# A change to a kernel

A Trainium2 kernel in Tile. Each change is traced through the code before it is run; then its result is given, and at the end why.

## The inputs

The reference program's inputs, by name, type and shape:

~~~text
x: float32 [8, 2048, 128]
adj: int32 [2048, 2048]
L0_gnn_W: float32 [128, 128]
L0_gnn_a: float32 [256, 1]
L0_gnn_node_weights: float32 [2048]
L0_gnn_node_bias: float32 [2048]
L0_gnn_ln_gamma: float32 [128]
L0_gnn_ln_beta: float32 [128]
L1_gnn_W_q: float32 [128, 128]
L1_gnn_W_k: float32 [128, 128]
L1_gnn_W_v: float32 [128, 128]
L1_gnn_W_o: float32 [128, 128]
L1_gnn_b_o: float32 [128]
L2_gnn_W_self: float32 [128, 128]
L2_gnn_b_self: float32 [128]
L2_gnn_W_neigh: float32 [128, 128]
L2_gnn_b_neigh: float32 [128]
L3_gnn_W: float32 [128, 128]
L3_gnn_a: float32 [256, 1]
~~~

## The kernel

This version passes the check below. Parts that the changes do not touch are left out, as marked.

~~~python
import math
from contextlib import ExitStack
import concourse.bass as bass
import concourse.tile as tile
from concourse import mybir
from concourse.masks import make_identity
from concourse._compat import with_exitstack
F32 = mybir.dt.float32
BF16 = mybir.dt.bfloat16
FP8 = mybir.dt.float8e4
I8 = mybir.dt.int8
I32 = mybir.dt.int32
# ... lines 13 to 15 left out
P = 128
EPS = 1e-5
ALPHA = 0.2
BIG = float(2.0**127)
HIGHEST = 3.0e38
UP = float(2.0**80)
NH = 4
HD = 32
@with_exitstack
def gnn_kernel(
    ctx: ExitStack,
    tc: tile.TileContext,
    x: bass.AP,
    adj: bass.AP,
    W0: bass.AP,
    a0: bass.AP,
    node_w: bass.AP,
    node_b: bass.AP,
    ln_g: bass.AP,
    ln_b: bass.AP,
    W_q: bass.AP,
    W_k: bass.AP,
    W_v: bass.AP,
    W_o: bass.AP,
    b_o: bass.AP,
    W_self: bass.AP,
    b_self: bass.AP,
    W_neigh: bass.AP,
    b_neigh: bass.AP,
    W3: bass.AP,
    a3: bass.AP,
    out: bass.AP,
):
    nc = tc.nc
    B, N, F = x.shape
    T = N // P
    G = T // 4
    assert F == P and N == 2048
    def pool(name, bufs, **kw):
        return ctx.enter_context(tc.tile_pool(name=name, bufs=bufs, **kw))
    const = pool("const", 1)
    xp = pool("xp", 12)
# ... lines 58 to 64 stand in the diff
    mtp = pool("mtp", 3)
    bp = pool("bp", 1)
    h0p = pool("h0p", 1)
    sp2 = pool("sp2", 1)
    hp3 = pool("hp3", 4)
    cp = pool("cp", 6)
    gp = pool("gp", 5)
    abp = pool("abp", 2)
    hpp = pool("hpp", 1)
    sm = pool("sm", 3)
# ... lines 75 to 81 stand in the diff
    count = [0]
    def new(pool_, tag, s, shape, dt=F32):
        count[0] += 1
# ... lines 85 to 92 stand in the diff
        return t.rearrange("p k f -> p (k f)")
    def bc_last(ap, n):
        return ap.unsqueeze(2).to_broadcast([ap.shape[0], ap.shape[1], n])
    def bc_mid(ap, n):
        return ap.unsqueeze(1).to_broadcast([ap.shape[0], n, ap.shape[1]])
    def x_chunk(b, g):
        return x[b, g * 512 : (g + 1) * 512, :].rearrange("(t p) f -> p t f", p=P)
    xs = {}
    def load_x(b):
        ts = []
        for g in range(G):
            t = new(xp, "x", "x", (P, 4, F))
            nc.sync.dma_start(out=t, in_=x_chunk(b, g))
            ts.append(t)
        xs[b].extend(ts)
# ... lines 108 to 111 left out
    stack = const.tile([P, HD], F32, name="stack")
    nc.vector.tensor_reduce(
        stack, ident.rearrange("p (g d) -> p d g", g=4), AX.X, ALU.add
# ... lines 115 to 138 left out
    nc.vector.tensor_scalar(bo1, bo1, -1.0, None, ALU.add)
# ... lines 140 to 146 left out
    pcol = psum1("pcol", (P, NR))
# ... lines 148 to 150 left out
    nc.vector.tensor_scalar(nw1, cols[:, 0:T], 1.0, None, ALU.add)
# ... lines 152 to 155 left out
    pw3 = psum1("pw3", (P, P))
# ... lines 157 to 159 left out
    pwa = psum1("pwa", (P, 2))
    nc.tensor.matmul(pwa, w3, a12_3, start=True, stop=True)
    nc.vector.tensor_copy(wa3, pwa)
    GROUPS = [(0, 3), (3, 3), (6, 3), (9, 3), (12, 2), (14, 2)]
    pm_all = [dr.tile([P, N], I8, tag=f"pm{it}", name=f"pm_all{it}") for it in range(T)]
    mt_all = [dr.tile([P, T, 512], FP8, tag=f"mt{g}", name=f"mt_all{g}") for g in range(G)]
    mg_all = [
        dr.tile([P, T, n * P], FP8, tag=f"mg{k}", name=f"mg_all{k}")
        for k, (_, n) in enumerate(GROUPS)
    ]
    dv_all = [dr.tile([P, 512], F32, tag=f"dv{g}", name=f"dv_all{g}") for g in range(G)]
    hb_all = [dr.tile([P, 4, P], F32, tag=f"hb{g}", name=f"hb_all{g}") for g in range(G)]
    class Steps(list):
        def add(self, weight, *fns):
            self.append((weight, fns))
        def skewed(self, n, stages, weight):
            for step in range(n + len(stages) - 1):
                fns = [
                    (lambda f=stages[s], i=step - s: f(i))
                    for s in reversed(range(len(stages)))
                    if 0 <= step - s < n
                ]
                self.add(weight * max(len(fns) / len(stages), 0.5), *fns)
# ... lines 183 to 191 stand in the diff
        done = 0.0
        k = 0
        for w, fns in a:
            out.add(w, *fns)
            done += w
            gone = sum(v for v, _ in b[:k])
            while k < len(b) and gone / wb < done / wa / share:
                out.add(*((b[k][0],) + tuple(b[k][1])))
                gone += b[k][0]
                k += 1
        for w, fns in b[k:]:
            out.add(w, *fns)
        return out
    def norm_stages(src, dst, relu=False):
        st = {}
        def stats(g):
            s = small("ln_s", (P, 4, 6))
            mv = small("ln_mv", (P, 4, 2))
            t = src(g)
# ... lines 211 to 214 left out
            ve = small("ln_ve", (P, 4))
            nc.vector.tensor_scalar(ve, mv[:, :, 1], EPS, None, ALU.add)
            st[g] = (mv, ve)
        def root(g):
            mv, ve = st[g]
            r = small("ln_r", (P, 4))
            nc.gpsimd.tensor_tensor(r, ve, neg_half[:, 0:4], ALU.pow)
            st[g] = (mv, r)
        def apply(g):
            mv, r = st.pop(g)
            t, d = src(g), dst(g)
            for k in range(4):
                nc.vector.tensor_scalar(
                    d[:, k, :], t[:, k, :], mv[:, k, 0:1], r[:, k : k + 1],
                    ALU.subtract, ALU.mult,
                )
        def shift(g):
            mv, r = st[g]
            m = small("ln_m", (P, 4))
            nc.vector.scalar_tensor_tensor(m, mv[:, :, 0], -1.0, r, ALU.mult, ALU.mult)
            st[g] = (m, r)
        def apply_relu(g):
            m, r = st.pop(g)
            t, d = src(g), dst(g)
            for k in range(4):
                nc.scalar.activation(
# ... lines 241 to 251 stand in the diff
            nc.tensor.matmul(pt[:, k, :], srcT[:, k * P : (k + 1) * P], w, start=True, stop=True)
        return pt
    def along_free(col, pt):
        for k in range(col.shape[1]):
            nc.tensor.transpose(pt[:, k, :], col[:, k : k + 1].to_broadcast([P, P]), ident)
    def gat_scores(st, g, hT, a12):
        if g == 0:
            st["s1"] = small("s1", (P, T))
            st["s2"] = small("s2", (P, T))
            st["s2a"] = small("s2a", (P, T))
            st["s2n"] = small("s2n", (P, T))
        c = slice(4 * g, 4 * g + 4)
# ... lines 264 to 279 stand in the diff
        pm = new(mg, "pm", "pmg", (P, N), I8)
        nc.sync.dma_start(out=pm, in_=pm_all[it])
        dump = new(op, "dump", "dump", (P, N), BF16)
        nc.vector.tensor_tensor_reduce(
            dump, st["s2b"], pm, UP, HIGHEST, ALU.add, ALU.min, st["mn"][:, it : it + 1]
        )
    def gat_loop(st, finish, maxima):
        steps = Steps()
        gr = {}
        def fetch(k):
            i0, n = GROUPS[k]
            gr[k] = {"mt": [], "e": {}}
        def fetch_mask(k, half):
            i0, n = GROUPS[k]
            t = new(mtp, "mt", "mg", (P, 8, n * P), FP8)
            nc.sync.dma_start(out=t, in_=mg_all[k][:, half * 8 : half * 8 + 8, :])
            gr[k]["mt"].append(t)
        def maximum(k, q):
            i0, n = GROUPS[k]
            if maxima and q < n:
                gat_maximum(st, i0 + q)
        def shifts(k):
            i0, n = GROUPS[k]
            s1 = st["s1"][:, i0 : i0 + n]
            u = small("gu", (P, 3))[:, 0:n]
            nc.vector.tensor_tensor(u, s1, st["mn"][:, i0 : i0 + n], ALU.subtract)
            m = small("gm", (P, 3))[:, 0:n]
            nc.vector.scalar_tensor_tensor(m, u, ALPHA, u, ALU.mult, ALU.max)
            ca = small("ca", (P, 3))[:, 0:n]
            nc.vector.tensor_tensor(ca, s1, m, ALU.subtract)
            cb = small("cb", (P, 3))[:, 0:n]
            nc.vector.scalar_tensor_tensor(cb, s1, ALPHA, m, ALU.mult, ALU.subtract)
            gr[k]["ca"], gr[k]["cb"] = ca, cb
        def spread(k, c):
            n = GROUPS[k][1]
# ... lines 315 to 321 stand in the diff
                return []
            return [
                [lambda: fetch(k), lambda: maximum(k, 0)],
                [lambda: fetch_mask(k, 0), lambda: maximum(k, 1)],
                [lambda: maximum(k, 2)],
                [lambda: shifts(k)],
                [lambda: spread(k, "a")],
                [lambda: spread(k, "b")],
            ]
        def low(k, jp):
            n = GROUPS[k][1]
# ... lines 333 to 336 left out
            for c in range(2):
                j = 2 * jp + c
                nc.scalar.activation(
                    e[:, c, :], gr[k]["b"], AF.Identity, bias=st["s2a"][:, j : j + 1]
                )
        def high(k, jp):
            e = gr[k]["e"][jp]
            for c in range(2):
                j = 2 * jp + c
                nc.vector.scalar_tensor_tensor(
                    e[:, c, :], gr[k]["a"], st["s2"][:, j : j + 1], e[:, c, :], ALU.add, ALU.max
# ... lines 348 to 351 left out
        def masked(k, jp):
            e = gr[k]["e"][jp]
            mt = gr[k]["mt"][jp // 4][:, (2 * jp) % 8 : (2 * jp) % 8 + 2, :]
            nc.vector.scalar_tensor_tensor(e, mt, BIG, e, ALU.mult, ALU.min)
        def product(k, jp):
            n = GROUPS[k][1]
            if jp == 0:
                gr[k]["acc"] = new(psg, "g", "gacc", (P, n, P + 1))
            e = gr[k]["e"].pop(jp)
            for c in range(2):
                j = 2 * jp + c
                for q in range(n):
                    nc.tensor.matmul(
                        gr[k]["acc"][:, q, :],
                        e[:, c, q * P : (q + 1) * P],
                        st["haug"][:, j, :],
# ... lines 368 to 371 left out
        def ended(k, jp):
            if jp != T // 2 - 1:
                return
            i0, n = GROUPS[k]
            acc = gr[k]["acc"]
            rec = small("grec", (P, 3))[:, 0:n]
            nc.vector.reciprocal(rec, acc[:, :, P])
            finish(i0, n, acc, rec)
            del gr[k]
        for fns in ahead(0):
            steps.add(2.0, *fns)
        items = []
        for k in range(len(GROUPS)):
# ... lines 385 to 387 left out
        for step in range(len(items) + len(stages) - 1):
            fns = []
            if step < len(items) and items[step]:
                k, jp = items[step]
                if jp == 0:
                    nxt = ahead(k + 1)
                if 0 < jp <= len(nxt):
                    fns += nxt[jp - 1]
            for s in reversed(range(len(stages))):
                if 0 <= step - s < len(items) and items[step - s]:
                    fns.append(lambda f=stages[s], a=items[step - s]: f(*a))
            steps.add(2.6, *fns)
        return steps
    def layer0_ahead(b):
        st, h, hT, h2T = {}, {}, {}, {}
# ... lines 403 to 405 left out
        def weigh(g):
            for k in range(4):
                t = 4 * g + k
                nc.gpsimd.tensor_scalar(
                    h[g][:, k, :], h[g][:, k, :], nw1[:, t : t + 1], nb[:, t : t + 1],
                    ALU.mult, ALU.add,
                )
        def turned(g):
            hT[g] = chunk("h0T")
            turn(h.pop(g), hT[g])
        def project(g):
            if g == 0:
# ... lines 418 to 424 stand in the diff
            nc.gpsimd.tensor_tensor(hv(g), hv(g), bc_mid(gam, 4), ALU.mult)
        def shift(g):
            nc.gpsimd.tensor_tensor(hv(g), hv(g), bc_mid(bet, 4), ALU.add)
        def turned2(g):
            h2T[g] = chunk("h0nT")
            turn(hv(g), h2T[g])
        steps = Steps()
        steps.skewed(
            G,
            [load]
            + norm_stages(lambda g: h[g], lambda g: h[g], relu=True)
            + [weigh, turned, project]
            + norm_stages(hv, hv)
            + [scale, shift, turned2, lambda g: gat_scores(st, g, h2T.pop(g), a12_0)],
            1.0,
        )
        return st, steps
    def layer0_maxima(st):
        steps = Steps()
        st["mn"] = None
        for g in range(G):
            steps.add(1.0, lambda g=g: gat_rows(st, g))
# ... lines 447 to 453 stand in the diff
            ex = new(hpp, "ex", "ex", (P, 3, P))
            for q in range(n):
                nc.vector.scalar_tensor_tensor(
                    hq[:, q, :], acc[:, q, 0:P], rec[:, q : q + 1], st["haug"][:, i0 + q, 0:P],
                    ALU.mult, ALU.add,
                )
            nc.scalar.activation(ex[:, 0:n, :], hq[:, 0:n, :], AF.Exp)
            for q in range(n):
# ... lines 462 to 468 stand in the diff
        h, hT = {}, {}
        qd = [new(dr2, f"qd{g}", "qd", (P, 512)) for g in range(G)]
        kd = [new(dr2, f"kd{g}", "kd", (P, 512)) for g in range(G)]
        vd = [new(dr2, f"vd{g}", "vd", (NH, P, 4, HD)) for g in range(G)]
        attn[b] = (qd, kd, vd)
        ready[b] = 0
        def hdst(g):
            if g not in h:
                h[g] = new(hp3, "h", "h", (P, 4, P))
            return h[g]
        def turned(g):
            hT[g] = chunk("h1T")
            turn(h.pop(g), hT[g], AF.Relu)
            nc.gpsimd.tensor_tensor(xb[g], xb[g], bc_mid(bo1, 4), ALU.add)
# ... lines 483 to 508 stand in the diff
            norm_stages(lambda g: xb[g], hdst) + [turned, project, project_v],
            1.0,
        )
        return steps
    def layer2(b):
        xb = xs[b]
        st, h = {}, {}
        hd = [new(dr2, f"hd{g}", "hd", (P, 512)) for g in range(G)]
        def hdst(g):
            if g not in h:
                h[g] = new(hp3, "h", "h", (P, 4, P))
            return h[g]
        def part0(g):
# ... lines 522 to 529 stand in the diff
                h[g], h[g], 0.0, st["hm"][:, 4 * g : 4 * g + 4, 0, :], ALU.max, ALU.subtract
            )
        def part1(g):
            nc.scalar.copy(st["hm"][:, 4 * g : 4 * g + 4, 1, :], h[g])
        def rest1(g):
            nc.vector.tensor_tensor(
                st["hm"][:, 4 * g : 4 * g + 4, 2, :], h[g],
# ... lines 537 to 539 left out
        steps = Steps()
        steps.skewed(
            G,
            norm_stages(lambda g: xb[g], hdst) + [part0, rest0, part1, rest1],
            4.0,
        )
        def fetch(g, half):
            t = new(mtp, "mt", "mt", (P, 8, 512), FP8)
            nc.sync.dma_start(out=t, in_=mt_all[g][:, half * 8 : half * 8 + 8, :])
            st["mt", g, half] = t
        def gather(g, q):
            if q == 0:
                st["pa"] = new(psg, "g", "pagg", (P, 512))
            for j in range(2 * q, 2 * q + 2):
                for s in range(3):
                    nc.tensor.matmul(
                        st["pa"],
                        st["hm"][:, j, s, :],
                        st["mt", g, j // 8][:, j % 8, :],
# ... lines 559 to 562 left out
        def mean(g):
            dv = chunk("dv")
            nc.sync.dma_start(out=dv, in_=dv_all[g])
            st["hT"] = chunk("h2T")
            nc.sync.dma_start(out=st["hT"], in_=hd[g])
            st["ag"] = chunk("agT")
            nc.vector.tensor_tensor(st["ag"], st["pa"], dv, ALU.mult)
        def combine(g):
            pt = psum1("pn")
            for k in range(4):
                c = slice(k * P, (k + 1) * P)
                nc.tensor.matmul(pt[:, k, :], st["hT"][:, c], wself, start=True, stop=False)
# ... lines 575 to 584 stand in the diff
            for q in range(8):
                fns = []
                if q == 1:
                    fns.append(lambda g=g: fetch(g, 1))
                if q == 4 and g + 1 < G:
                    fns.append(lambda g=g: fetch(g + 1, 0))
                if q == 2 and g:
                    fns.append(lambda g=g: combine(g - 1))
                fns.append(lambda g=g, q=q: gather(g, q))
                agg.add(0.3, *fns)
            agg.add(0.3, lambda g=g: mean(g))
        agg.add(1.0, lambda: combine(G - 1))
        return steps, agg
    def layer3(b):
        xb = xs[b]
        st, h, hT = {}, {}, {}
# ... lines 601 to 603 left out
            return h[g]
        def turned(g):
            hT[g] = chunk("h3T")
            turn(h.pop(g), hT[g], AF.Relu)
        def project(g):
            if g == 0:
# ... lines 610 to 616 stand in the diff
            norm_stages(lambda g: xb[g], hdst)
            + [turned, project, lambda g: gat_scores(st, g, hT.pop(g), wa3)],
            1.0,
        )
        for g in range(G):
            pre.add(1.0, lambda g=g: gat_rows(st, g))
        def finish(i0, n, acc, rec):
            for q in range(n):
                it = i0 + q
                xg = xb[it // 4][:, it % 4, :]
                nc.vector.scalar_tensor_tensor(
                    xg, acc[:, q, 0:P], rec[:, q : q + 1], xg, ALU.mult, ALU.add
                )
                if it % 4 == 3:
                    g = it // 4
                    nc.sync.dma_start(
                        out=out[b, g * 512 : (g + 1) * 512, :].rearrange("(t p) f -> p t f", p=P),
                        in_=xb[g],
                    )
        return pre, gat_loop(st, finish, True)
    pending = []
    ks_t, vv_t, masks = {}, {}, {}
    def heads(b, hh):
        assert ready[b] == G
        qd, kd, vd = attn[b]
        r = slice(hh * HD, (hh + 1) * HD)
        k = new(kp, "ks", "ks", (P, 512))
        v = new(kp, "vv", "vv", (P, T, HD))
        for g in range(G):
            nc.sync.dma_start(out=k[g * HD : (g + 1) * HD, :], in_=kd[g][r, :])
            nc.sync.dma_start(out=v[:, 4 * g : 4 * g + 4, :], in_=vd[g][hh])
        ks_t[b, hh], vv_t[b, hh] = k, v
    def queries(b, ib, hh):
        t = new(qp, "qr", "qr", (P, 256))
        src = attn[b][0][ib // 2][hh * HD : (hh + 1) * HD, (ib % 2) * 256 : (ib % 2) * 256 + 256]
        for g in range(4):
            nc.sync.dma_start(out=t[g * HD : (g + 1) * HD, :], in_=src)
        return t
    def mask_rows(b, it):
        t = new(mp, "pm", "pm", (P, N), I8)
        nc.sync.dma_start(out=t, in_=pm_all[it])
# ... lines 658 to 698 stand in the diff
            pair["acc"] = new(psa, "acc", "acc", (P, 2, 256))
        for g in range(4):
            j = 4 * w + g
# ... lines 702 to 708 stand in the diff
            )
    def finished(blk):
        pair, ib, b, ao = blk["pair"], blk["ib"], blk["b"], blk["ao"]
        p = blk["hh"] // 2
        def copy():
            ao[p] = new(op, f"oT{p}", "oT", (P, 512))
            nc.scalar.copy(ao[p], flat(pair["acc"]))
            if p == 1:
                ao["rec"] = new(op, "rec", "rec", (P, 2, P))
                nc.vector.reciprocal(
                    ao["rec"].rearrange("p t (h d) -> p t h d", h=NH),
# ... lines 720 to 726 stand in the diff
                    stack,
                    ao[h // 2][:, (h % 2) * 256 : (h % 2) * 256 + 256],
                    start=True,
                    stop=True,
                )
            for t in range(2):
                nc.tensor.transpose(
                    ao["ps"][:, 1, t * P : (t + 1) * P],
# ... lines 735 to 741 stand in the diff
            nc.vector.tensor_tensor(ao["T"], ao["ps"][:, 0, :], rT, ALU.mult)
        def back():
            pw = psum1("pwo", (P, 2, P))
            for t in range(2):
                nc.tensor.matmul(
                    pw[:, t, :], ao["T"][:, t * P : (t + 1) * P], wo, start=True, stop=True
# ... lines 748 to 758 stand in the diff
            if n < len(blocks):
                b, ib, hh = blocks[n]
                blk.update(b=b, ib=ib, hh=hh)
                if n == 0:
                    for t in range(2):
                        mask_rows(0, t)
                    heads(0, 0)
                    state["ahead"] = queries(b, ib, hh)
                blk["q"] = state["ahead"]
                blk["mn"] = small("amn", (P, 2))
                if hh % 2 == 0:
                    state["pair"] = {}
                blk["pair"] = state["pair"]
                if hh == 0:
                    state["ao"] = {"sum": small("asum", (P, 2, NH))}
                blk["ao"] = state["ao"]
            else:
                blk["none"] = True
            state["new"] = blk
        def prefetch():
            if n + 1 < len(blocks):
                b, ib, hh = blocks[n + 1]
                if (b, hh) not in ks_t:
                    heads(b, hh)
                state["ahead"] = queries(b, ib, hh)
                if hh in (2, 3) and (ib < N // 256 - 1 or b + 1 < B):
                    b2, i2 = (b, ib + 1) if ib < N // 256 - 1 else (b + 1, 0)
                    mask_rows(b2, 2 * i2 + hh - 2)
        def real(k):
            return state[k] is not None and "none" not in state[k]
        def sub(t, s):
            def go():
# ... lines 791 to 825 stand in the diff
    def mask_steps():
        steps = Steps()
        st = {}
# ... lines 829 to 846 stand in the diff
                dst = st["m"][:, g * 8 : (g + 1) * 8, c : c + P]
                if g == 0:
# ... lines 849 to 863 stand in the diff
            cnt = const.tile([P, T], F32, name="cnt")
            nc.vector.tensor_scalar(cnt, nsum, -1.0 / 64.0, float(N), ALU.mult, ALU.add)
            has = const.tile([P, T], F32, name="has")
            nc.vector.tensor_scalar(has, cnt, 0.0, None, ALU.is_gt)
            deg = const.tile([P, T], F32, name="deg")
            nc.vector.tensor_scalar(deg, cnt, 1.0, None, ALU.max)
            dinv = const.tile([P, T], F32, name="dinv")
            nc.vector.reciprocal(dinv, deg)
            for g in range(G):
                pt = psum1("pdv")
                along_free(dinv[:, 4 * g : 4 * g + 4], pt)
                dv = chunk("dvs")
                nc.scalar.copy(dv, flat(pt))
                nc.sync.dma_start(out=dv_all[g], in_=dv)
                hb = new(hp3, "h", "hbs", (P, 4, P))
                for k in range(4):
                    nc.vector.scalar_tensor_tensor(
                        hb[:, k, :], bneigh, has[:, 4 * g + k : 4 * g + k + 1], bself,
                        ALU.mult, ALU.add,
                    )
# ... lines 884 to 889 stand in the diff
        mybir.EngineType.Activation,
        mybir.EngineType.Pool,
    }
    with tc.manual_schedule(engines=ENGINES):
# ... lines 894 to 927 stand in the diff
            if b >= 1:
                pre2, agg = layer2(b - 1)
                side.extend(pre2)
                pre3, loop3 = layer3(b - 1)
            else:
# ... lines 933 to 938 stand in the diff
                side.extend(merged(agg, top) if agg else top)
                side.add(0.0, lambda b=b: load_x(b + 1))
                loop0 = layer0_loop(b + 1, sts[b + 1])
                side.extend(merged(loop0, pre3) if pre3 else loop0)
                tail = before_attention(b + 1)
                if 0 < b < B - 2:
                    sts[b + 2], pre0 = layer0_ahead(b + 2)
                    tail.extend(pre0)
                if loop3:
                    side.extend(merged(loop3, tail, 0.7))
                else:
                    side.extend(tail)
            else:
                side.extend(agg + pre3 + loop3)
            if b == 0:
                work(side, per - SUB - 2)
                sts[2], side = layer0_ahead(2)
            work(side, (b + 1) * per + LAG if b + 1 < B else len(mains))
# ... lines 957 to 964 stand in the diff
    "L0_gnn_W",
    "L0_gnn_a",
    "L0_gnn_node_weights",
    "L0_gnn_node_bias",
    "L0_gnn_ln_gamma",
    "L0_gnn_ln_beta",
# ... lines 971 to 983 left out
def kernel(**inputs):
# ... lines 985 to 991 left out
    for name in _INS:
        a = _np.ascontiguousarray(inputs[name])
        arrays[f"in_{name}_dram"] = a
        args.append(
            nc.dram_tensor(
                f"in_{name}_dram", a.shape, _mybir.dt.from_np(a.dtype), kind="ExternalInput"
            ).ap()
        )
    for i, (shape, dtype) in enumerate(_OUTS):
        dt = _mybir.dt.from_np(_np.dtype(dtype))
        args.append(nc.dram_tensor(f"out_{i}_dram", shape, dt, kind="ExternalOutput").ap())
# ... lines 1003 to 1007 left out
~~~

## The check

Each version is built for the chip and then run in the instruction-level simulator with its race detector on. The run must end, and the outputs must be finite and agree with the reference within bounds. A version can fail by a data race, a semaphore race, a deadlock, NaN or inf, wrong values, a read of memory that it has not written, or a refusal by the build. The simulator fills memory that was never written with NaN and refuses most reads of bytes that still belong to an earlier tile. Tile gives a tile its slot at its first write; tiles of one tag take their slots in the order in which the code first writes them, while other ready work may be reordered; a deadlock over slots is found when the kernel is built.

## Change 1, to the kernel above

~~~diff
--- before.py
+++ after.py
@@ -58,7 +58,7 @@
     kp = pool("kp", 5)
     qp = pool("qp", 2)
     ep = pool("ep", 4)
-    tp = pool("tp", 5)
+    tp = pool("tp", 2)
     op = pool("op", 1)
     mp = pool("mp", 4)
     mg = pool("mg", 2)
@@ -75,7 +75,7 @@
     sl = pool("sl", 8)
     dr = pool("dr", 1, space=bass.MemoryType.DRAM)
     dr2 = pool("dr2", 2, space=bass.MemoryType.DRAM)
-    ps4 = pool("ps4", 1, space=bass.MemoryType.PSUM)
+    ps2 = pool("ps2", 2, space=bass.MemoryType.PSUM)
     ps1 = pool("ps1", 2, space=bass.MemoryType.PSUM)
     psa = pool("psa", 1, space=bass.MemoryType.PSUM)
     psg = pool("psg", 1, space=bass.MemoryType.PSUM)
@@ -85,8 +85,20 @@
         return pool_.tile(list(shape), dt, tag=tag, name=f"{s}_{count[0]}")
     def small(s, shape, dt=F32):
         return new(sl if s.startswith("ln_") else sm, s, s, shape, dt)
+    unread = []
     def psum1(s, shape=(P, 4, P), dt=F32):
+        while len(unread) > 1:
+            unread.pop(0)[0]()
         return new(ps1, "ps1", s, shape, dt)
+    def later(f):
+        unread.append([f])
+        return unread[-1]
+    def settle(item=None):
+        for u in [u for u in unread if item is None or u is item]:
+            unread.remove(u)
+            u[0]()
+    def psum2(s, shape=(P, 8, P), dt=F32):
+        return new(ps2, "ps2", s, shape, dt)
     def chunk(s):
         return new(cp, "c", s, (P, 512))
     def flat(t):
@@ -183,9 +195,12 @@
         @property
         def weight(self):
             return sum(w for w, _ in self)
-    def run(fns):
-        for f in fns:
-            f()
+    def run(steps):
+        for _, fns in steps:
+            settle()
+            for f in fns:
+                f()
+        settle()
     def merged(a, b, share=1.0):
         out = Steps()
         wa, wb = a.weight, b.weight
@@ -241,11 +256,15 @@
                     d[:, k, :], t[:, k, :], AF.Relu, bias=m[:, k : k + 1], scale=r[:, k : k + 1]
                 )
         return [stats, root, shift, apply_relu] if relu else [stats, root, apply]
-    def turn(src, dst, func=AF.Copy):
+    def turn(src, dst, func=AF.Copy, to=None):
         pt = psum1("ptr")
         for k in range(4):
             nc.tensor.transpose(pt[:, k, :], src[:, k, 0:P], ident)
-        nc.scalar.activation(dst, flat(pt), func)
+        def read():
+            nc.scalar.activation(dst, flat(pt), func)
+            if to is not None:
+                nc.sync.dma_start(out=to, in_=dst)
+        later(read)
     def rows_times(srcT, w, name):
         pt = psum1(name)
         for k in range(4):
@@ -264,16 +283,18 @@
         pc = psum1("psc", (P, 4, 2))
         for k in range(4):
             nc.tensor.matmul(pc[:, k, :], hT[:, k * P : (k + 1) * P], a12, start=True, stop=True)
-        nc.vector.tensor_copy(st["s1"][:, c], pc[:, :, 0])
-        nc.vector.tensor_copy(st["s2"][:, c], pc[:, :, 1])
-        nc.vector.tensor_scalar(st["s2a"][:, c], st["s2"][:, c], ALPHA, None, ALU.mult)
-        nc.vector.tensor_scalar(st["s2n"][:, c], st["s2"][:, c], -1.0 / UP, None, ALU.mult)
+        def read():
+            nc.vector.tensor_copy(st["s1"][:, c], pc[:, :, 0])
+            nc.vector.tensor_copy(st["s2"][:, c], pc[:, :, 1])
+            nc.vector.tensor_scalar(st["s2a"][:, c], st["s2"][:, c], ALPHA, None, ALU.mult)
+            nc.vector.tensor_scalar(st["s2n"][:, c], st["s2"][:, c], -1.0 / UP, None, ALU.mult)
+        later(read)
     def gat_rows(st, g):
         if g == 0:
             st["s2b"] = new(sp2, "s2b", "s2b", (P, N))
         pt = psum1("ps2b")
         along_free(st["s2n"][:, 4 * g : 4 * g + 4], pt)
-        nc.scalar.copy(st["s2b"][:, g * 512 : (g + 1) * 512], flat(pt))
+        later(lambda: nc.scalar.copy(st["s2b"][:, g * 512 : (g + 1) * 512], flat(pt)))
     def gat_maximum(st, it):
         if st.get("mn") is None:
             st["mn"] = small("mn", (P, T))
@@ -315,7 +336,7 @@
             pt = psum1("pab", (P, n, P))
             along_free(gr[k]["c" + c], pt)
             t = new(abp, c, c, (P, n * P))
-            nc.scalar.copy(t, flat(pt))
+            later(lambda: nc.scalar.copy(t, flat(pt)))
             gr[k][c] = t
         def ahead(k):
             if k >= len(GROUPS):
@@ -418,7 +439,7 @@
                 st["haug"] = new(h0p, "h0", "haug", (P, T, P + 1))
                 nc.gpsimd.memset(st["haug"][:, :, P : P + 1], 1.0)
             pt = rows_times(hT.pop(g), w0, "ph")
-            nc.scalar.copy(st["haug"][:, 4 * g : 4 * g + 4, 0:P], pt)
+            later(lambda: nc.scalar.copy(st["haug"][:, 4 * g : 4 * g + 4, 0:P], pt))
         def hv(g):
             return st["haug"][:, 4 * g : 4 * g + 4, 0:P]
         def scale(g):
@@ -447,7 +468,7 @@
         for it in range(T):
             steps.add(1.0, lambda it=it: gat_maximum(st, it))
         return steps
-    def layer0_loop(b, st):
+    def layer0_loop(b, st, maxima=False):
         xb = xs[b]
         def finish(i0, n, acc, rec):
             hq = new(hpp, "hp", "hp", (P, 3, P))
@@ -462,7 +483,7 @@
                 xg = xb[(i0 + q) // 4][:, (i0 + q) % 4, :]
                 nc.vector.scalar_tensor_tensor(xg, ex[:, q, :], 1.0, xg, ALU.min, ALU.add)
                 nc.vector.scalar_tensor_tensor(xg, hq[:, q, :], 0.0, xg, ALU.max, ALU.add)
-        return gat_loop(st, finish, False)
+        return gat_loop(st, finish, maxima)
     attn, ready = {}, {}
     def before_attention(b):
         xb = xs[b]
@@ -483,26 +504,32 @@
         def project(g):
             pq = psum1("pq", (P, 512))
             nc.tensor.matmul(pq, wq, hT[g], start=True, stop=True)
-            qs = chunk("qs")
-            nc.scalar.activation(qs, pq, AF.Copy, scale=-1.0 / (math.sqrt(HD) * UP))
-            nc.sync.dma_start(out=qd[g], in_=qs)
+            def read_q():
+                qs = chunk("qs")
+                nc.scalar.activation(qs, pq, AF.Copy, scale=-1.0 / (math.sqrt(HD) * UP))
+                nc.sync.dma_start(out=qd[g], in_=qs)
+            later(read_q)
             pk = psum1("pk", (P, 512))
             nc.tensor.matmul(pk, wk, hT[g], start=True, stop=True)
-            kc = chunk("kc")
-            nc.scalar.copy(kc, pk)
-            nc.sync.dma_start(out=kd[g], in_=kc)
+            def read_k():
+                kc = chunk("kc")
+                nc.scalar.copy(kc, pk)
+                nc.sync.dma_start(out=kd[g], in_=kc)
+            later(read_k)
         def project_v(g):
             pv = rows_times(hT.pop(g), wv, "pv")
-            vc = chunk("vc")
-            nc.scalar.copy(
-                vc.rearrange("p (h k d) -> p h k d", h=NH, k=4),
-                pv.rearrange("p k (h d) -> p h k d", h=NH),
-            )
-            nc.sync.dma_start(
-                out=vd[g].rearrange("h p k d -> p h (k d)"),
-                in_=vc.rearrange("p (h c) -> p h c", h=NH),
-            )
-            ready[b] += 1
+            def read_v():
+                vc = chunk("vc")
+                nc.scalar.copy(
+                    vc.rearrange("p (h k d) -> p h k d", h=NH, k=4),
+                    pv.rearrange("p k (h d) -> p h k d", h=NH),
+                )
+                nc.sync.dma_start(
+                    out=vd[g].rearrange("h p k d -> p h (k d)"),
+                    in_=vc.rearrange("p (h c) -> p h c", h=NH),
+                )
+                ready[b] += 1
+            later(read_v)
         steps = Steps()
         steps.skewed(
             G,
@@ -522,8 +549,7 @@
             if g == 0:
                 st["hm"] = new(bp, "big", "hm", (P, T, 3, P), BF16)
             t = chunk("h2T")
-            turn(h[g], t, AF.Relu)
-            nc.sync.dma_start(out=hd[g], in_=t)
+            turn(h[g], t, AF.Relu, hd[g])
             nc.scalar.activation(st["hm"][:, 4 * g : 4 * g + 4, 0, :], h[g], AF.Relu)
         def rest0(g):
             nc.vector.scalar_tensor_tensor(
@@ -575,10 +601,12 @@
                 nc.tensor.matmul(pt[:, k, :], st["ag"][:, c], wneigh, start=False, stop=True)
             hb = chunk("hb")
             nc.sync.dma_start(out=hb, in_=flat(hb_all[g]))
-            y = chunk("y")
-            nc.vector.tensor_tensor(y, flat(pt), hb, ALU.add)
-            xg = flat(xb[g])
-            nc.vector.scalar_tensor_tensor(xg, y, 0.0, xg, ALU.max, ALU.add)
+            def read():
+                y = chunk("y")
+                nc.vector.tensor_tensor(y, flat(pt), hb, ALU.add)
+                xg = flat(xb[g])
+                nc.vector.scalar_tensor_tensor(xg, y, 0.0, xg, ALU.max, ALU.add)
+            later(read)
         agg = Steps()
         agg.add(0.3, lambda: fetch(0, 0))
         for g in range(G):
@@ -610,7 +638,7 @@
                 st["haug"] = new(bp, "big", "haug", (P, T, P + 1))
                 nc.gpsimd.memset(st["haug"][:, :, P : P + 1], 1.0)
             pt = rows_times(hT[g], w3T, "ph3")
-            nc.scalar.copy(st["haug"][:, 4 * g : 4 * g + 4, 0:P], pt)
+            later(lambda: nc.scalar.copy(st["haug"][:, 4 * g : 4 * g + 4, 0:P], pt))
         pre = Steps()
         pre.skewed(
             G,
@@ -658,41 +686,44 @@
         masks[b, it] = t
     def scores(blk, t):
         b, hh = blk["b"], blk["hh"]
-        sc = new(ps4, "ps4", "sc", (P, N))
+        blk["sc"] = [psum2("sc", (P, 1024)) for _ in range(2)]
         for g in range(4):
             r = slice(g * HD, (g + 1) * HD)
             nc.tensor.matmul(
-                sc[:, g * 512 : (g + 1) * 512],
+                blk["sc"][g // 2][:, (g % 2) * 512 : (g % 2 + 1) * 512],
                 blk["q"][r, t * P : (t + 1) * P],
                 ks_t[b, hh][r, :],
                 start=True,
                 stop=True,
             )
-        blk["sc"] = sc
     def masked_scores(blk, t):
         b = blk["b"]
         e = new(ep, "e", "e", (P, N))
-        nc.vector.tensor_tensor_reduce(
-            e, blk["sc"], masks[b, 2 * blk["ib"] + t], UP, HIGHEST, ALU.add, ALU.min,
-            blk["mn"][:, t : t + 1],
-        )
+        pm = masks[b, 2 * blk["ib"] + t]
+        mh = small("amh", (P, 2))
+        for h in range(2):
+            c = slice(h * 1024, (h + 1) * 1024)
+            nc.vector.tensor_tensor_reduce(
+                e[:, c], blk["sc"][h], pm[:, c], UP, HIGHEST, ALU.add, ALU.min, mh[:, h : h + 1]
+            )
+        nc.vector.tensor_tensor(blk["mn"][:, t : t + 1], mh[:, 0:1], mh[:, 1:2], ALU.min)
         blk["e"].append(e)
     def exponentials(blk, t):
         nc.scalar.activation(
             blk["e"][t], blk["e"][t], AF.Exp, scale=-1.0, bias=blk["mn"][:, t : t + 1],
             accum_out=blk["ao"]["sum"][:, t, blk["hh"] : blk["hh"] + 1],
         )
-    def turned(blk, q):
-        pt = psum1("pt", (P, 2, 2, P))
-        for c in range(2):
+    def turned(blk, w):
+        pt = psum2("pt", (P, 4, 2, P))
+        for c in range(4):
             for t in range(2):
-                j = 2 * q + c
+                j = 4 * w + c
                 nc.tensor.transpose(pt[:, c, t, :], blk["e"][t][:, j * P : (j + 1) * P], ident)
-        blk["pt", q] = pt
-    def copied(blk, q):
-        eT = new(tp, "eT", "eT", (P, 2, 256))
-        nc.scalar.copy(eT, blk.pop(("pt", q)).rearrange("p c t n -> p c (t n)"))
-        blk["eT"][q] = eT
+        blk["pt", w] = pt
+    def copied(blk, w):
+        eT = new(tp, "eT", "eT", (P, 4, 256))
+        nc.scalar.copy(eT, blk.pop(("pt", w)).rearrange("p c t n -> p c (t n)"))
+        blk["eT"][w] = eT
     def values(blk, w):
         pair = blk["pair"]
         if "acc" not in pair:
@@ -702,7 +733,7 @@
             nc.tensor.matmul(
                 pair["acc"][g * HD : (g + 1) * HD, blk["hh"] % 2, :],
                 vv_t[blk["b"], blk["hh"]][:, j, :],
-                blk["eT"][j // 2][:, j % 2, :],
+                blk["eT"][w][:, g, :],
                 start=(w == 0),
                 stop=(w == T // 4 - 1),
                 skip_group_check=True,
@@ -720,7 +751,7 @@
                     ao["sum"].unsqueeze(3).to_broadcast([P, 2, NH, HD]),
                 )
         def gather():
-            ao["ps"] = new(psa, "acc", "po", (P, 2, 256))
+            ao["ps"] = psum1("po", (P, 2, 256))
             for h in range(NH):
                 nc.tensor.matmul(
                     ao["ps"][h * HD : (h + 1) * HD, 0, :],
@@ -735,7 +766,8 @@
                     ao["rec"][:, t, :],
                     ident,
                 )
-        def weigh():
+            ao["weigh"] = later(weighed)
+        def weighed():
             rT = new(op, "rT", "rT", (P, 256))
             nc.scalar.copy(rT, ao["ps"][:, 1, :])
             ao["T"] = new(op, "aoT", "aoT", (P, 256))
@@ -748,11 +780,18 @@
                 )
             k = 2 * (ib % 2)
             xg = xs[b][ib // 2][:, k : k + 2, :]
-            nc.vector.tensor_tensor(xg, pw, xg, ALU.add)
-        return [copy, gather, weigh, back] if p == 1 else [copy]
+            ao["last"] = later(lambda: nc.vector.tensor_tensor(xg, pw, xg, ALU.add))
+        def wait():
+            pass
+        if p == 0:
+            return [wait, copy]
+        return [
+            wait, copy, wait, gather, wait, lambda: settle(ao["weigh"]), wait, back, wait,
+            lambda: settle(ao["last"]),
+        ]
     blocks = [(b, ib, hh) for b in range(B) for ib in range(N // 256) for hh in range(NH)]
     SUB = 12
-    state = {"copy": None, "old": None, "older": None, "ahead": None, "pair": None, "ao": None}
+    state = {"exp": None, "old": None, "older": None, "ahead": None, "pair": None, "ao": None}
     def block_steps(n):
         blk = {"e": [], "eT": {}}
         def begin():
@@ -791,35 +830,31 @@
                 if t == 0 and s == 0:
                     begin()
                 old, older = state["old"], state["older"]
-                if s == 0:
-                    if n < len(blocks):
-                        scores(blk, t)
-                if s == 1 and t == 0 and real("older"):
-                    values(older, T // 4 - 1)
-                if s == 1 and t == 1 and real("old"):
-                    values(old, 1)
-                if s == 5 and real("old"):
-                    values(old, 2 * t)
-                if 1 <= s <= 4 and real("old"):
-                    turned(old, 4 * t + s - 1)
-                if state["copy"]:
-                    state["copy"]()
-                    state["copy"] = None
-                if 1 <= s <= 4 and real("old"):
-                    state["copy"] = lambda: copied(old, 4 * t + s - 1)
-                if s == 1 and n < len(blocks):
+                if s == 0 and n < len(blocks):
+                    scores(blk, t)
+                if s < 2:
+                    if t == 0 and real("older"):
+                        values(older, 2 + s)
+                    if t == 1 and real("old"):
+                        values(old, s)
+                if s == 0 and state["exp"]:
+                    exponentials(*state["exp"])
+                    state["exp"] = None
+                if s == 2 and n < len(blocks):
                     masked_scores(blk, t)
-                if t == 0 and s == 1:
+                    state["exp"] = (blk, t)
+                if s in (3, 4) and real("old"):
+                    turned(old, 2 * t + s - 3)
+                if s in (4, 5) and real("old"):
+                    copied(old, 2 * t + s - 4)
+                if s == 2 and t == 0:
                     prefetch()
-                if t == 0 and s == 1 and real("older") and older["hh"] % 2 == 1:
-                    pending.extend(finished(older))
+                    if real("older") and older["hh"] % 2 == 1:
+                        pending.extend(finished(older))
                 if pending:
                     pending.pop(0)()
-                if s == 5:
-                    if n < len(blocks):
-                        exponentials(blk, t)
-                    if t == 1:
-                        state["older"], state["old"] = old, blk
+                if t == 1 and s == 5:
+                    state["older"], state["old"] = old, blk
             return go
         return [sub(t, s) for t in range(2) for s in range(6)]
     nsum = const.tile([P, T], F32, name="nsum")
@@ -829,18 +864,20 @@
         def one(it):
             at = new(ep, "e", "adj", (P, N), I32)
             nc.sync.dma_start(out=at, in_=adj[it * P : (it + 1) * P, :])
-            nb01 = new(mtp, "mt", "nb01", (P, N), BF16)
+            nb01 = new(op, "dump", "nb01", (P, N), BF16)
             nc.vector.tensor_scalar(nb01, at, 0.0, None, ALU.is_gt)
             pmt = new(mp, "pm", "pmt", (P, N), I8)
             nc.scalar.activation(
                 pmt, nb01, AF.Copy, scale=-64.0, bias=64.0, accum_out=nsum[:, it : it + 1]
             )
             nc.sync.dma_start(out=pm_all[it], in_=pmt)
-            if it % 4 == 0:
-                st["m"] = new(bp, "big", "mst", (P, T, 512), FP8)
-            c = (it % 4) * P
+            gk = next(k for k, (i, n) in enumerate(GROUPS) if i <= it < i + n)
+            i0, n = GROUPS[gk]
+            if it == i0:
+                st["m"] = new(ep, "e", "mst", (P, T, n * P), FP8)
+            c = (it - i0) * P
             for g in range(T // 8):
-                pt = psum1("pmask", (P, 8, P), BF16)
+                pt = psum2("pmask", (P, 8, P), BF16)
                 for k in range(8):
                     jt = g * 8 + k
                     nc.tensor.transpose(pt[:, k, :], nb01[:, jt * P : (jt + 1) * P], ident_bf)
@@ -849,15 +886,8 @@
                     nc.vector.tensor_copy(dst, pt, saturate=False)
                 else:
                     nc.scalar.copy(dst, pt, saturate=False)
-            if it % 4 == 3:
-                nc.sync.dma_start(out=mt_all[it // 4], in_=st["m"])
-                for k, (i0, n) in enumerate(GROUPS):
-                    lo, hi = max(i0, it - 3), min(i0 + n, it + 1)
-                    if lo < hi:
-                        nc.sync.dma_start(
-                            out=mg_all[k][:, :, (lo - i0) * P : (hi - i0) * P],
-                            in_=st["m"][:, :, (lo - it + 3) * P : (hi - it + 3) * P],
-                        )
+            if it == i0 + n - 1:
+                nc.sync.dma_start(out=mg_all[gk], in_=st["m"])
         for it in range(T):
             steps.add(5.0, lambda it=it: one(it))
         def degrees():
@@ -884,6 +914,15 @@
                 nc.sync.dma_start(out=hb_all[g], in_=hb)
         steps.add(5.0, degrees)
         return steps
+    def regroup():
+        for k, (i0, n) in enumerate(GROUPS):
+            for g in range(G):
+                lo, hi = max(i0, 4 * g), min(i0 + n, 4 * g + 4)
+                if lo < hi:
+                    nc.sync.dma_start(
+                        out=mt_all[g][:, :, (lo - 4 * g) * P : (hi - 4 * g) * P],
+                        in_=mg_all[k][:, :, (lo - i0) * P : (hi - i0) * P],
+                    )
     ENGINES = {
         mybir.EngineType.PE,
         mybir.EngineType.DVE,
@@ -894,34 +933,41 @@
         st0, pre = layer0_ahead(0)
         xs[0] = []
         load_x(0)
-        for _, fns in merged(mask_steps(), pre):
-            run(fns)
-        rest = Steps()
-        rest.extend(layer0_maxima(st0))
-        rest.extend(layer0_loop(0, st0))
+        masks_all = mask_steps()
+        early, late = Steps(masks_all[:10]), Steps(masks_all[10:])
+        rest = merged(early, pre)
+        for g in range(G):
+            rest.add(1.0, lambda g=g: gat_rows(st0, g))
+        rest.extend(merged(layer0_loop(0, st0, True), late, 0.35))
         rest.extend(before_attention(0))
-        for _, fns in rest:
-            run(fns)
+        run(rest)
         mains = []
         for n in range(len(blocks) + 2):
             mains.extend(block_steps(n))
         per = SUB * NH * (N // 256)
-        LAG = 2 * SUB + 8
+        LAG = 2 * SUB + 14
         pos = [0]
         def work(side, end):
             first = pos[0]
-            side = [(w / len(fns), f) for w, fns in side for f in fns]
-            total, done, k = sum(w for w, _ in side), 0.0, 0
+            side = [
+                (w / len(fns), f, k == 0) for w, fns in side for k, f in enumerate(fns)
+            ]
+            total, done, k = sum(w for w, _, _ in side), 0.0, 0
+            def one(w, f, first):
+                if first:
+                    settle()
+                f()
+                return w
             while pos[0] < end:
                 mains[pos[0]]()
                 pos[0] += 1
                 want = total * (pos[0] - first) / (end - first)
                 while k < len(side) and done <= want:
-                    side[k][1]()
-                    done += side[k][0]
+                    done += one(*side[k])
                     k += 1
-            for _, f in side[k:]:
-                f()
+            for item in side[k:]:
+                one(*item)
+            settle()
         sts = {}
         for b in range(B):
             side = Steps()
@@ -933,6 +979,7 @@
                 agg = pre3 = loop3 = None
                 sts[1], pre = layer0_ahead(1)
                 side.extend(pre)
+                side.add(0.0, regroup)
             if b + 1 < B:
                 xs[b + 1] = []
                 top = layer0_maxima(sts[b + 1])
@@ -957,8 +1004,13 @@
         assert not pending
         pre2, agg = layer2(B - 1)
         pre3, loop3 = layer3(B - 1)
-        for _, fns in pre2 + agg + pre3 + loop3:
-            run(fns)
+        rest = Steps(pre2)
+        ahead = list(pre3)
+        for k, step in enumerate(agg):
+            rest.append(step)
+            if k > 13 and k % 9 == 5:
+                rest.append(ahead.pop(0))
+        run(rest + ahead + loop3)
 _INS = [
     "x",
     "adj",
~~~

### Trace

Step 1, hunks in order.
- `tp` goes 5 to 2; `ps4` (1 slot) becomes `ps2` (2 slots).
- `unread`, `later`, `settle` and `psum2` are new; `psum1` drains `unread` to one entry before it allocates. `run` settles before each step.
- `turn`, `gat_scores`, `gat_rows`, `spread`, both `project`s, `project_v`, `combine` and layer 3's `project` defer their PSUM reads.
- `layer0_loop` gains `maxima`.
- Attention: `sc` is two (P,1024) tiles; `mh` joins two minima; `turned`/`copied` handle four chunks; `values` indexes `eT[w]`.
- `finished`: `po` moves to `ps1`; the list has waits and settles.
- `sub` has a new order; exponentials go through `state["exp"]`.
- Masks: `nb01` in `op`/"dump", `mst` in `ep`/"e" by GROUPS; `regroup` fills `mt_all` from `mg_all`.
- Driver: early/late masks, LAG = 38, `work` settles, the last layers interleave.

Step 2, PSUM space. `sc` is 1024*4 = 4096 B, two banks; two slots make 4. `ps1` has 2, `psa` 1 (2*256*4 = 2048 B), `psg` 1 (its largest tile, `pagg`, is 512*4 = 2048 B). The sum is 8, and the Trainium skill gives 8 banks per partition. `pt` (P,4,2,P) is also 4096 B. Each score matmul writes 512 fp32, one bank, and the four row tiles g = 0..3 go to four different banks, so the skill's warning about row tiles in one bank is not met.

Step 3, SBUF. `tp` falls from 5*2 KiB to 2*4 KiB. `mst` is at most 16*384 = 6144 B in a slot already sized 8192 B; `nb01` is 4096 B, the size of `dump`. Only `amh` adds, a few bytes. No growth.

Step 4, can a deferred read lose its PSUM tile? At most one unread tile remains when `psum1` allocates, and the reader of any third-oldest tile has then been emitted. In `project`: unread [x], `pq` gives [x, pq]; `pk` pops x first. No closure calls `psum1` itself. `pdv` is read at once. Two slots suffice.

Step 5, is any deferred destination read before its writer is emitted? `turned(g)` and `project(g)` are neighbouring stages of `skewed`, so in different steps; `run` settles first, and `work` does so through the flag `k == 0`. `project` then `stats` on `hv`, `gat_scores` then `gat_rows` (`s2n`), and `spread` b then `low` are likewise a step apart. In `part0` the `hd` store moved inside `read`, after the activation. Closures take function parameters or locals, so no late binding. `weighed` sets `ao["T"]`; `settle(ao["weigh"])` stands before `back`. An earlier settle by side work only makes the later one find nothing.

Step 6, attention order for one block. s=0: `scores` takes both `ps2` slots. s=2: `masked_scores` reads both. s=3: `turned`; s=4: `turned` then `copied`; s=5: `copied`. Both slots have their readers before the next s=0. With `tp` = 2: copied 0 and 1 at t=0; values 0 and 1 at t=1, s=0 and 1; copied 2 and 3 after that; values 2 and 3 in the next block at s=0 and 1. No third live `eT`. Chunk j = 4w+g sits at `eT[w][:, g, :]`, matching `turned`.

Step 7, exponentials. Row tile t=0 runs at (t=1, s=0), t=1 at the next block's (t=0, s=0); `turned(old, 0)` is at s=3, after both. The bias `mn` is joined from `mh` at s=2. The "e" tag holds two of `old` and two of `blk`, four slots. `begin()` before the delayed exponential allocates new `amn` and `asum`, three slots each, and `exponentials` uses its own `blk`.

Step 8, the accumulator. The copy of an odd head's pair comes at t=0, s=3; the next pair's first `values` is `values(old, 0)` at t=1, s=0. One `psa` slot is enough. The p=1 list has 10 entries, popped at t=0 s=2..5 and t=1 s=0..5: 4+6 = 10, so `assert not pending` holds in the last block. For b the last settle is at b*per+23, below LAG 38, where `layer2` starts to read x.

Step 9, masks. Early covers rows 0..9, and the first group uses rows 0..2. Do rows 10 and 11 come before group 3? Loop weight, without unseen gap items, is at least 12+52*2.6 = 147.2 and late 35; with share 0.35 late advances at up to 0.68 of done. Row 11 is added by done = 10; group 3 is fetched during group 2, past done 50. Rows 12..15 and `degrees` end near 51, before group 4 is fetched past done 74. `mst` started at row 9 lives on to row 11 with only `adj` beside it in "e". `nb01` has all its readers emitted inside `one`, so the single `dump` slot passes on in order.

Step 10, `regroup`. For g=0: group 0 gives columns 0..383 and group 1 gives 384..511; g=3: group 4 gives 0..255, group 5 the rest. All of `mt_all` is written in b=0's side, before `layer2(0)` in b=1. `mg_all` is written earlier by `one`.

Step 11, `assert ready[b] == G` now depends on a deferred increment. For b=0 work ends at per-14 and settles; the prefetch is at per-10. For b=B-2 the total side weight is at least about 361.6 (21.1+12.1+20+147.2+9+147.2+5). The last tail step is added at 63 % of `loop3`, leaving 52; its settle comes at relative position 361.6-52 over 361.6 times 384, about 329. The prefetch is at 384-10-38 = 336. Lines 385 to 387 are left out; gap items of weight 2.6 would lower the 329, to about 326 for six of them. It holds with little room.

Step 12, the final interleave. `agg` has 38 steps; k = 14, 23, 32 take three `pre3` steps. `combine(0)` is at k=12 and settled at 13, before `stats(0)`; `combine(1)` at 21, `combine(2)` at 30, likewise. `haug` in "big" is made at the fifth `pre3` step, after the last `gather` of `hm`, so the single `bp` slot makes no cycle.

Step 13, operands. `mh`'s halves are SBUF fp32 for VectorE; `masked_scores` has one PSUM input; ScalarE copies read PSUM; DMA touches only DRAM and SBUF.

Step 14, weighing. No fault was found. The riskiest new access is the head load of the next batch after a deferred `ready[b] += 1`, closed by the positions 329 against 336 and by `settle()` in `one`. Next is the two-slot `ps1`, closed by `while len(unread) > 1`. The forecast is a pass.

Verdict before the run: it passes the check (chance of passing: 84 in 100).

### Result

The version passed the check. It also gave the right result on a Trainium2 chip.

## Why change 1 passed

A near version read memory that it had not written, or went out of bounds:

~~~text
RuntimeError: Attempt to read data for sbuf tensor h2T_1569_7399 (id: 1082) accessed memory that's uninitialized
~~~

From that version to this one:

~~~diff
--- before.py
+++ after.py
@@ -257,9 +257,13 @@
                 )
         return [stats, root, shift, apply_relu] if relu else [stats, root, apply]
-    def turn(src, dst, func=AF.Copy):
+    def turn(src, dst, func=AF.Copy, to=None):
         pt = psum1("ptr")
         for k in range(4):
             nc.tensor.transpose(pt[:, k, :], src[:, k, 0:P], ident)
-        later(lambda: nc.scalar.activation(dst, flat(pt), func))
+        def read():
+            nc.scalar.activation(dst, flat(pt), func)
+            if to is not None:
+                nc.sync.dma_start(out=to, in_=dst)
+        later(read)
     def rows_times(srcT, w, name):
         pt = psum1(name)
@@ -546,6 +550,5 @@
                 st["hm"] = new(bp, "big", "hm", (P, T, 3, P), BF16)
             t = chunk("h2T")
-            turn(h[g], t, AF.Relu)
-            nc.sync.dma_start(out=hd[g], in_=t)
+            turn(h[g], t, AF.Relu, hd[g])
             nc.scalar.activation(st["hm"][:, 4 * g : 4 * g + 4, 0, :], h[g], AF.Relu)
         def rest0(g):
~~~

`turn` now emits only the transposes at once. The ScalarE activation that fills `dst` waits in `unread` until a `settle` or a later `psum1`. Anything emitted before then that reads `dst` would therefore stand ahead of its only writer.

`part0` has such a reader: the store of `t` to `hd[g]`. The version passes `hd[g]` as `to`, and `read` issues `nc.sync.dma_start(out=to, in_=dst)` directly after `nc.scalar.activation(dst, flat(pt), func)`. Tile then sees a write followed by a read and orders the two.

The near version deferred only the activation and left `nc.sync.dma_start(out=hd[g], in_=t)` after the call to `turn`. The message is a read of uninitialized bytes in `h2T_1569_7399`. `mean` uses the name `h2T` too, but its tile is filled by a DMA before `combine` reads it, so the tile is that of `part0`. The two hunks that part the versions touch just this store.

The rule comes from the code and the message: a read gets a dependency only on writes already emitted. Before change 1 `turn` emitted its activation at once, which protected the same store line.

The other users of `turn` read `dst` one `skewed` step later, after `settle()` in `run` or in `work`.

The trace in hindsight. Step 5 decided it: it saw that "the `hd` store moved inside `read`, after the activation". Step 14 ranked the `ready[b]` assert as riskiest and left this store out.

Step 8 is false: "For b the last settle is at b*per+23" is batch b-1; for b it is (b+1)*per+23. Its margin against 38 holds.

Step 9's "only `adj` beside it" rests on left-out lines, since the allocation in `low` is not printed. The weight 147.2 in steps 9 and 11 also leaves out the unseen gap items and one more step of the loop; step 11 then allowed for the gap items.

The pass settles the narrow 329 against 336 of step 11 for the tested B.

To carry over. When a change defers the instruction that fills a tile, list every reader of that tile, DMA stores included, and check that each is emitted after the deferred writer or moved into the same closure.
